# A change to a kernel

A Trainium2 kernel in raw Bass. Each change is traced through the code before it is run; then its result is given, and at the end why.

## The inputs

From the reference program:

~~~python
kernel_name = 'mk_adj_resnorm_d4_adj_r2_ca4e2f'
~~~

The reference program's inputs, by name, type and shape:

~~~text
x: float32 [1354, 256]
adj: float32 [1354, 1354]
L0_gnn_weight: float32 [256, 256]
L1_gnn_W_sa: float32 [256, 256]
L1_gnn_a_sa: float32 [1, 512]
L1_gnn_W_gcnb: float32 [256, 256]
L1_gnn_b_gcnb: float32 [256]
L1_gnn_Wa: float32 [1, 512]
L1_gnn_ba: float32 [1]
L1_gnn_Wb: float32 [1, 512]
L1_gnn_bb: float32 [1]
L2_gnn_W: float32 [256, 256]
L2_gnn_b: float32 [256]
L3_gnn_W_stack: float32 [2, 256, 512]
~~~

## The kernel

This version passes the check below. Parts that the changes do not touch are left out, as marked.

~~~python
# ... lines 1 to 4 stand in the diff
BF16 = mybir.dt.bfloat16
F32R = mybir.dt.float32r
ALU = mybir.AluOpType
ACT = mybir.ActivationFunctionType
AX = mybir.AxisListType
P = 128
BANK = 512
LN_EPS = 1e-5
ATTN_EPS = 1e-5
SLOPE = 0.01
# ... lines 15 to 17 left out
        self.sem = sem
class Own:
    def __init__(self, eng, sem):
        self.eng, self.sem, self.n = eng, sem, 0
# ... lines 22 to 25 left out
    def link(self, ins):
        self.eng.wait_ge(self.sem, self.mark(ins))
def gnn_stack(nc, x, adj, w0, w_sa, a_sa, w_gcn, b_gcn, wa, ba, wb, bb, w2, b2, w3, out):
    N, D = x.shape
    T = -(-N // P)
    FULL = N // P
    TAIL = N - FULL * P
    NP = T * P
    KD = D // P
    assert D == 2 * P and T - FULL == 1 and w3.shape[0] == 2
    CH = [(c, min(c + BANK, N)) for c in range(0, N, BANK)]
    NC = len(CH)
    EB = BANK // P
    BANKS_T = -(-T // EB)
    RING = 4
    MASKS = 6
    PARTS = 3
    XW = [6, 7, 3, 4, 5, 6]
    QB = [(0, 1), (2, 3), (5, 0), (0, 1), (0, 1), (2, 3)]
    SB = [0, 1, 4]
    G = 2 * NC
# ... lines 47 to 56 stand in the diff
        return g * EB, min(g * EB + EB, T)
    ctx = ExitStack()
    with ctx:
        ctx.enter_context(nc.allow_non_contiguous_dma(reason="weight vectors as columns"))
        def sb(name, shape, dt=F32):
            return ctx.enter_context(nc.sbuf_tensor(name, shape, dt))
        def sem(name):
            return Count(ctx.enter_context(nc.semaphore(name)))
        adjT = sb("adjT", [P, T, NP])
        x_all = sb("x_all", [P, T, D])
        xs = sb("xs", [P, 2, D])
        vbuf = sb("vbuf", [P, 4, D])
        ident = sb("ident", [P, P])
# ... lines 70 to 74 left out
        def early(name, offset, shape):
            return nc.alloc_sbuf_tensor_at(name, shape, F32, offset=old_base + offset)
# ... lines 77 to 85 left out
        W3_base = nc.sbuf_base - 16 * KD * D
# ... lines 87 to 108 left out
        rden = sb("rden", [P, G, EB])
# ... lines 110 to 114 left out
        SLOT = T * D * 4
# ... lines 116 to 122 left out
        at_w = at_g + 2 * NP * 2
# ... lines 124 to 126 left out
        def at(name, offset, shape, dt=F32):
            return nc.alloc_sbuf_tensor_at(name, shape, dt, offset=base + offset)
# ... lines 129 to 136 left out
        w0s = at("w0s", 13 * LONG + 2 * KB, [P, KD, D], BF16)
        w0neg = at("w0neg", 13 * LONG + 3 * KB, [P, KD, D], BF16)
        w0T = at("w0T", 13 * LONG + 4 * KB, [P, KD, D], BF16)
        a_b = at("a_b", 14 * LONG, [P, 2 * D])
        Ub = at("Ub", 14 * LONG + 8 * D, [P, 2, KD, P])
        eb = at("eb", at_e, [P, RING, NP])
        xhl = at("xhl", at_e, [P, T, 2, D], F32R)
        zT = at("zT", at_z, [P, KD, NP])
        bias2 = at("bias2", at_z, [P, T, D])
        rows2 = at("rows2", at_h, [P, 2, NP])
        hT = at("hT", at_h, [P, KD, NP])
        cT = at("cT", at_h, [P, KD, NP])
        xb = at("xb", at_x, [P, T, D])
        xp5 = at("xp5", at_p, [P, T, D])
        nslb = at("nslb", at_n, [P, NP])
        esumb = at("esumb", at_s, [P, NP])
        mask_at = [at_m + b * LONG for b in range(3)] + [at_n, at_g, at_s]
        maskT = [at(f"maskT{b}", o, [P, NP], F32R) for b, o in enumerate(mask_at)]
        signs = at("signs", at_g, [P, 2, NP], BF16)
        M3 = at("M3", at_w, [P, 2, KD, D])
        W3T = at("W3T", at_e + 3 * LONG + 8 * D, [P, 2, KD, D])
        Wh = [at("Wh0", 0, [P, T, D]), at("Wh1", at_h, [P, T, D])]
        xT = [at("xT0", SLOT, [P, KD, NP]), at("xT1", at_z, [P, KD, NP])]
        QT = at("QT", at_x, [P, KD, NP])
# ... lines 161 to 168 stand in the diff
        def bankb(b):
            return psum[:, b, :].bitcast(BF16)
        adj_in = [sem("adj_in_0"), sem("adj_in_1"), sem("adj_in_2")]
        adj_in_tail = sem("adj_in_tail")
        rows2_in = [sem("rows2_in_even"), sem("rows2_in_odd")]
# ... lines 174 to 203 left out
        class Ready:
            xT_ready, proj_ready = sem("mean_xT_ready"), sem("mean_proj_ready")
        C = Ready
        q_done, qT_ready, s_done, st_ready, rm_step = sem("q_done"), sem("qT_ready"), sem("s_done"), sem("st_ready"), sem("rm_step")
        max_turned, negmax_ready, dgm_ready, max_ready = (
# ... lines 209 to 215 stand in the diff
        NG = Norm("gat")
        block = ctx.enter_context(nc.Block())
        def chunk(g):
            c0, c1 = CH[g % NC]
            return c0, c1, c1 - c0
# ... lines 221 to 228 stand in the diff
        def tiles_to(g):
            return sum(len(tiles(n)) for n in range(g))
        @block.sync
        def _(sp):
            def load_rows(i):
# ... lines 234 to 237 left out
            for g in range(BANKS_T):
                t0, t1 = grp(g)
                t1 = min(t1, FULL)
                sp.dma_start(x_all[:, t0:t1, :], x[t0 * P:t1 * P, :].rearrange("(t p) d -> p t d", p=P)).then_inc(x_in[g].sem, 16)
            sp.wait_ge(pads_zero.sem, 1)
            sp.dma_start(x_all[0:64, FULL, :], x[FULL * P:FULL * P + 64, :]).then_inc(x_in[BANKS_T - 1].sem, 16)
            sp.dma_start(x_all[64:TAIL, FULL, :], x[FULL * P + 64:N, :]).then_inc(x_in[BANKS_T - 1].sem, 16)
# ... lines 245 to 270 left out
        def _(pool):
            nc.gpsimd.memset(ident[:, :], 0.0).then_inc(pool_chain.sem, 1)
# ... lines 273 to 292 left out
            def rsqrt(nm, i):
                r = kk(i)
                pool.wait_ge(nm.var_ready.sem, i + 1)
                nc.gpsimd.tensor_tensor(rstd[0:r, i % 4, :], veps[0:r, i % 4, :], nhalf[0:r, :], ALU.pow)\
                    .then_inc(nm.rstd_ready.sem, 1)
            for i in range(T):
                rsqrt(NA, i)
            for i in range(T):
                r = kk(i)
                pool.wait_ge(NA.x_ready.sem, T)
                nc.gpsimd.tensor_scalar(xp5[0:r, i, :], x_all[0:r, i, :], 0.5, 1.0, ALU.add, ALU.mult).then_inc(xp5_ready.sem, 1)
# ... lines 304 to 312 left out
            def low_half(i):
                r = kk(i)
                pool.wait_ge(xh_ready.sem, i + 1)
                nc.gpsimd.tensor_tensor(xhl[0:r, i, 1, :], x_all[0:r, i, :], xhl[0:r, i, 0, :], ALU.subtract)\
                    .then_inc(xl_ready.sem, 1)
            def add_bias2(i):
                r = kk(i)
                pool.wait_ge(b2_scaled.sem, i + 1)
                nc.gpsimd.tensor_tensor(bias2[0:r, i, :], bias2[0:r, i, :], x_all[0:r, i, :], ALU.add).then_inc(xb2_ready.sem, 1)
            for i in range(T):
                rsqrt(NB, i)
                low_half(i)
                add_bias2(i)
            for i in range(T):
                rsqrt(NM, i)
            def add_probs(g, j):
                r, w = kk(j), chunk(g)[2]
                e = es[:, g % 2, 0:w]
                pool.wait_ge(prob_ready.sem, g * T + j + 1)
                if j == 0:
                    if g >= 2:
                        pool.wait_ge(gat_den.sem, g - 1)
                    nc.gpsimd.tensor_copy(e, buf(g)[:, 0, 0:w]).then_inc(es_added.sem, 1)
                else:
# ... lines 337 to 352 stand in the diff
            own = Own(act, act_own.sem)
            act.dma_start(w0n[:, :, :], w0.rearrange("(k p) d -> p k d", p=P)).then_inc(w0_in.sem, 16)
            def adj_evac(i):
                if i >= PARTS:
                    act.wait_ge(agga_done.sem, i - PARTS + 1)
                for g in range(BANKS_T):
                    k0, k1 = grp(g)
                    act.wait_ge(adjT_turned.sem, i * BANKS_T + g + 1)
                    src = bank((i % 2) * BANKS_T + g, 0, (k1 - k0) * P).rearrange("p (k n) -> p k n", n=P)
                    nc.scalar.activation(adjT[:, k0:k1, i * P:(i + 1) * P], src, ACT.Copy)
                    nc.scalar.activation(hi[:, i % PARTS, k0:k1, :], src, ACT.Copy).then_inc(adjT_banks_read.sem, 1)
# ... lines 364 to 367 left out
            nc.scalar.activation(w0T[:, :, :], bankb(7)[:, 0:KD * D].rearrange("p (k n) -> p k n", k=KD),
                                 ACT.Copy).then_inc(w0T_ready.sem, 1)
            for g in range(BANKS_T):
                t0, t1 = grp(g)
                act.wait_ge(pos_ps.sem, g + 1)
                nc.scalar.activation(posT[:, :, t0 * P:t1 * P],
                                     bankb(3 + g).rearrange("p (k n) -> p k n", k=KD)[:, :, 0:(t1 - t0) * P],
                                     ACT.Copy).then_inc(posT_ready.sem, 1)
            for i in range(1, T):
                adj_evac(i)
            def degree(n, rows, src, dst):
                act.wait_ge(act_own.sem, own.mark(nc.scalar.activation(signs[0:rows, n % 2, 0:N], src, ACT.Sign)))
# ... lines 380 to 392 left out
            for i in range(T):
# ... lines 394 to 397 left out
                nc.scalar.activation(dg[0:r, i % 4, :], ident[0:r, :], ACT.Copy, scale=nsl[0:r, i:i + 1]).then_inc(dg_ready.sem, 1)
            for c, (c0, c1) in enumerate(CH):
                act.wait_ge(dg_used.sem, -(-c1 // P))
                nc.scalar.activation(nslb[:, c0:c1], bank(6 + c % 2, 0, c1 - c0), ACT.Copy).then_inc(nslb_ready.sem, 1)
# ... lines 402 to 407 left out
            for c, (c0, c1) in enumerate(CH):
                for m in range(KD):
                    act.wait_ge(z_done.sem, c * KD + m + 1)
                    nc.scalar.activation(zT[:, m, c0:c1], bank(c * KD + m, 0, c1 - c0), ACT.Copy).then_inc(zT_ready.sem, 1)
# ... lines 412 to 424 left out
            for c, (c0, c1) in enumerate(CH):
                for m in range(KD):
                    act.wait_ge(h_done.sem, c * KD + m + 1)
                    nc.scalar.activation(hT[:, m, c0:c1], bank(c * KD + m, 0, c1 - c0), ACT.Copy).then_inc(hT_ready.sem, 1)
            def w3T_evac(l):
                if l == 1:
                    act.wait_ge(m3_ps.sem, 1)
                for half in range(2):
                    act.wait_ge(w3_turned.sem, 2 * l + half + 1)
                    nc.scalar.activation(W3T[:, half, :, :], bank(half).rearrange("p (k n) -> p k n", k=KD),
                                         ACT.Copy).then_inc(w3T_ready.sem, 1)
            def m3_evac(l):
                act.wait_ge(m3_ps.sem, l + 1)
                nc.scalar.activation(M3[:, l, :, :], bank(2).rearrange("p (k n) -> p k n", k=KD),
                                     ACT.Copy).then_inc(m3_ready.sem, 1)
            def gate(i):
                r = kk(i)
                act.wait_ge(gate_in.sem, i + 1)
                nc.scalar.activation(vbuf[0:r, i % 4, :], vbuf[0:r, i % 4, :], ACT.Tanh, scale=0.5).then_inc(gate_ready.sem, 1)
            def high_half(i):
                r = kk(i)
                act.wait_ge(NB.x_ready.sem, i + 1)
                nc.scalar.activation(xhl[0:r, i, 0, :], x_all[0:r, i, :], ACT.Copy).then_inc(xh_ready.sem, 1)
            def scale_b2(i):
# ... lines 449 to 452 left out
                nc.scalar.activation(bias2[0:r, i, :], b2b[0:r, :], ACT.Copy, scale=brow[0:r, i:i + 1]).then_inc(b2_scaled.sem, 1)
# ... lines 454 to 464 left out
            for c, (c0, c1) in enumerate(CH):
                for m in range(KD):
                    act.wait_ge(c_done.sem, c * KD + m + 1)
                    nc.scalar.activation(cT[:, m, c0:c1], bank(c * KD + m, 0, c1 - c0), ACT.Copy).then_inc(cT_ready.sem, 1)
            def xT_evac(i):
                r = kk(i)
                act.wait_ge(c_turned.sem, i + 1)
                nc.scalar.activation(xT[0][:, :, i * P:i * P + r], bank(2 + i % 2, 0, KD * P)
                                     .rearrange("p (k n) -> p k n", k=KD)[:, :, 0:r], ACT.Copy).then_inc(C.xT_ready.sem, 1)
            def wh_evac(i):
                r = kk(i)
                act.wait_ge(wh_done.sem, i + 1)
                nc.scalar.activation(Wh[0][0:r, i, :], psum[0:r, 5, 0:D], ACT.Copy).then_inc(C.proj_ready.sem, 1)
            def q_evac(g):
                c0, c1, w = chunk(g)
                for m in range(KD):
                    act.wait_ge(q_done.sem, g * KD + m + 1)
                    nc.scalar.activation(QT[:, m, c0:c1], bank(QB[g][m], 0, w), ACT.Copy).then_inc(qT_ready.sem, 1)
            def st_copy(g, j):
                r, w = kk(j), chunk(g)[2]
                n = g * T + j
                act.wait_ge(rm_step.sem, n + 1)
                if j == 0 and g >= 2:
                    act.wait_ge(sum_done.sem, min(g - 1, NC))
                if j == 0 and g == G - 1:
                    act.wait_ge(xT1_ready.sem, NC)
                nc.scalar.activation(buf(g)[0:r, j, 0:w], psum[0:r, SB[n % 3], 0:w], ACT.Copy).then_inc(st_ready.sem, 1)
            def max_diag(g):
                act.wait_ge(negmax_ready.sem, g + 1)
                if g >= 1:
                    act.wait_ge(max_ready.sem, g)
                for n, i in enumerate(tiles(g)):
                    r = kk(i)
                    nc.scalar.activation(dg[0:r, n, :], ident[0:r, :], ACT.Copy, scale=negmax[0:r, n:n + 1]).then_inc(dgm_ready.sem, 1)
            def exp_probs(g, j):
                r, w = kk(j), chunk(g)[2]
                act.wait_ge(sub_done.sem, g * T + j + 1)
                nc.scalar.activation(buf(g)[0:r, j, 0:w], buf(g)[0:r, j, 0:w], ACT.Exp).then_inc(prob_ready.sem, 1)
            def wh1_evac(i):
                r = kk(i)
                act.wait_ge(wh1_done.sem, i + 1)
                nc.scalar.activation(Wh[1][0:r, i, :], psum[0:r, WB[i], 0:D], ACT.Copy).then_inc(wh1_ready.sem, 1)
            def den_diag(g):
                act.wait_ge(rden_ready.sem, g + 1)
                if g >= 1:
                    act.wait_ge(rden_spread.sem, g)
                for n, i in enumerate(tiles(g)):
                    r = kk(i)
                    nc.scalar.activation(dgd[0:r, n, :], ident[0:r, :], ACT.Copy, scale=rden[0:r, g, n:n + 1]).then_inc(dgd_ready.sem, 1)
            def rdb_evac(g):
                w = chunk(g)[2]
                act.wait_ge(rden_spread.sem, g + 1)
                if g >= 1:
                    act.wait_ge(gat_read.sem, g)
# ... lines 519 to 543 stand in the diff
                    exp_probs(g, s + 2)
            def turnover(g, last):
                exp_probs(g + 1, 0)
                exp_probs(g + 1, 1)
                den_diag(g)
                for s in range(last):
                    both(g + 1, s)
                    if s == 1:
                        rdb_evac(g)
# ... lines 553 to 556 left out
            max_diag(1)
            turnover(0, T)
            max_diag(2)
            q_evac(3)
            turnover(1, CROSS)
            exp_probs(2, T - 1)
            q_evac(4)
            den_diag(2)
            wh1_evac(0)
            wh1_evac(1)
            rdb_evac(2)
            for i in range(2, CROSS):
                wh1_evac(i)
            for j in range(CROSS, T):
                st_copy(3, j)
            q_evac(5)
            max_diag(3)
            wh1_evac(CROSS)
            wh1_evac(CROSS + 1)
            exp_probs(3, 0)
# ... lines 577 to 599 stand in the diff
            own.link(nc.vector.memset(x_all[:, FULL, :], 0.0))
            nc.vector.memset(adj_rows[:, :, N:NP], 0.0).then_inc(pads_zero.sem, 1)
            nc.vector.memset(rdeg[:, :], 0.0)
            nc.vector.memset(attraw[:, :, :], 0.0)
            nc.vector.memset(xdot[:, :, :], 0.0)
            own.link(nc.vector.memset(Ub[:, :, :, :], 0.0))
            dve.wait_ge(w0_in.sem, 16)
            own.link(nc.vector.tensor_scalar(w0neg[:, :, :], w0n[:, :, :], 0.0, None, ALU.is_lt))
# ... lines 608 to 617 left out
            def positive(g):
                t0, t1 = grp(g)
                dve.wait_ge(x_in[g].sem, 48 if g == BANKS_T - 1 else 16)
                nc.vector.tensor_scalar(pos[:, t0:t1, :], x_all[:, t0:t1, :], 0.0, None, ALU.is_gt).then_inc(pos_ready.sem, 1)
# ... lines 622 to 642 left out
            def norm_stats(nm, i, v):
                r = kk(i)
                own.link(nc.vector.bn_stats(stats[0:r, i % 4, :], v))
                nc.vector.memset(idle[:, :], 0.0)
                own.link(nc.vector.bn_aggr(mv[0:r, i % 4, :], stats[0:r, i % 4, :]))
                nc.vector.tensor_scalar(veps[0:r, i % 4, :], mv[0:r, i % 4, 1:2], LN_EPS, None, ALU.add).then_inc(nm.var_ready.sem, 1)
            def norm_apply(nm, i, v):
                r = kk(i)
                dve.wait_ge(nm.rstd_ready.sem, i + 1)
                nc.vector.tensor_scalar(x_all[0:r, i, :], v, mv[0:r, i % 4, 0:1], rstd[0:r, i % 4, :], ALU.subtract,
                                        ALU.mult).then_inc(nm.x_ready.sem, 1)
# ... lines 654 to 660 left out
            def dot(n, i, vec, dst):
# ... lines 662 to 664 left out
                nc.vector.tensor_tensor_reduce(out=dots[0:r, n % 2, :], in0=x_all[0:r, i, :], in1=vec[0:r, :], scale=1.0, scalar=0.0,
                                               op0=ALU.mult, op1=ALU.add, accum_out=dst[0:r, :]).then_inc(dots_done.sem, 1)
# ... lines 667 to 669 left out
            for i in range(T):
                finish_a(i)
                if i == 0:
                    dve.wait_ge(ubc_ps.sem, 1)
                    nc.vector.tensor_copy(ubc[:, :, :], bank(7).rearrange("p (h n) -> p h n", h=2)).then_inc(ubc_ready.sem, 1)
# ... lines 675 to 686 left out
            def scores(j):
# ... lines 688 to 693 left out
                if j == 0:
                    dve.wait_ge(nslb_ready.sem, NC)
# ... lines 696 to 753 left out
            def attn_sum(i):
                r = kk(i)
                dve.wait_ge(hp_done.sem, i + 1)
                nc.vector.scalar_tensor_tensor(out=vbuf[0:r, i % 4, :], in0=psum[0:r, 6 + i % 2, 0:D], scalar=coef[0:r, i:i + 1],
                                               in1=xb[0:r, i, :], op0=ALU.mult, op1=ALU.add).then_inc(gate_in.sem, 1)
# ... lines 759 to 799 left out
            def max_reduce(g):
# ... lines 801 to 806 left out
                if len(whole) < len(tiles(g)):
                    n = len(whole)
                    last = nc.vector.tensor_reduce(negmax[0:TAIL, n:n + 1], psum[0:TAIL, 6, n * P:(n + 1) * P], AX.X, ALU.max, negate=True)
                last.then_inc(negmax_ready.sem, 1)
            def soft_step(g, j):
                c0, c1, w = chunk(g)
                if j < T:
# ... lines 814 to 816 left out
                    dve.wait_ge(st_ready.sem, g * T + j + 1)
                    nc.vector.tensor_tensor(buf(g)[0:r, j, 0:w], buf(g)[0:r, j, 0:w], psum[0:r, 7, 0:w], ALU.add).then_inc(sub_done.sem, 1)
                if j >= 2:
                    r = kk(j - 2)
                    dve.wait_ge(es_added.sem, g * T + j - 1)
                    nc.vector.tensor_tensor(buf(g)[0:r, j - 2, 0:w], buf(g)[0:r, j - 2, 0:w], adjT[0:r, j - 2, c0:c1], ALU.mult)\
                        .then_inc(pt_ready.sem, 1)
            def rden_cols(g):
                dve.wait_ge(gat_den.sem, g + 1)
                whole = [n for n in tiles(g) if kk(n) == P]
                n = len(whole)
                last = nc.vector.reciprocal(rden[:, g, 0:n], bank(6, 0, n))
                if n < len(tiles(g)):
                    last = nc.vector.reciprocal(rden[0:TAIL, g, n:n + 1], psum[0:TAIL, 6, n:n + 1])
                last.then_inc(rden_ready.sem, 1)
# ... lines 832 to 874 stand in the diff
            def finish_out(i):
                r = kk(i)
                if i >= 2:
                    dve.wait_ge(out_done[i % 2].sem, 16 * (i // 2))
                dve.wait_ge(NG.rstd_ready.sem, i + 1)
                nc.vector.tensor_scalar(xs[0:r, i % 2, :], vbuf[0:r, i % 4, :], mv[0:r, i % 4, 0:1], rstd[0:r, i % 4, :], ALU.subtract,
                                        ALU.mult).then_inc(out_ready.sem, 1)
# ... lines 882 to 887 left out
            def turnover(g, last):
                soft_step(g + 1, 0)
                soft_step(g + 1, 1)
                rden_cols(g)
                for s in range(last):
                    both(g + 1, s)
                    if s == 1:
                        scale_t(g)
                    if s == 2:
                        add_t(g)
                        leaky_t(g)
# ... lines 899 to 905 left out
            turnover(1, CROSS)
            for s in range(CROSS + 2, T + 2):
                soft_step(2, s)
            rden_cols(2)
            scale_t(2)
            add_t(2)
            leaky_t(2)
            for j in range(CROSS, T):
# ... lines 914 to 917 left out
            for s in range(T):
                both(3, s)
            max_reduce(4)
            soft_step(4, 0)
# ... lines 922 to 955 stand in the diff
            def adj_turn(i):
                if i == FULL:
                    pe.wait_ge(adj_in_tail.sem, 32)
                else:
                    pe.wait_ge(adj_in[i % 3].sem, 16 * (i // 3 + 1))
                for g in range(BANKS_T):
# ... lines 962 to 966 left out
                    for k in range(k0, k1):
                        last = nc.tensor.transpose(bank((i % 2) * BANKS_T + g, (k - k0) * P, (k - k0 + 1) * P),
                                                   adj_rows[:, i % 3, k * P:(k + 1) * P], ident[:, :])
# ... lines 970 to 1042 left out
            def spread_left(c):
                c0, c1 = CH[c]
# ... lines 1045 to 1078 left out
            def z_proj(i):
                r = kk(i)
                if i == 0:
                    pe.wait_ge(nslb_ready.sem, NC)
                    pe.wait_ge(zT_ready.sem, NC * KD)
# ... lines 1084 to 1103 left out
            def h_proj(i):
                r = kk(i)
                pe.wait_ge(hT_ready.sem, KD * ((i * P) // BANK + 1))
# ... lines 1107 to 1114 left out
            def c_part(j):
# ... lines 1116 to 1118 left out
                if j == 0:
                    pe.wait_ge(hT_ready.sem, NC * KD)
# ... lines 1121 to 1164 left out
            def c_proj(i):
                r = kk(i)
                pe.wait_ge(cT_ready.sem, KD * ((i * P) // BANK + 1))
# ... lines 1168 to 1175 left out
            def turn_mean(i):
# ... lines 1177 to 1180 left out
                if i == 0:
                    pe.wait_ge(cT_ready.sem, NC * KD)
# ... lines 1183 to 1194 left out
            def q_mul(g):
                l = g // NC
                c0, c1, w = chunk(g)
                if l == 0:
                    pe.wait_ge(C.xT_ready.sem, tiles(g)[-1] + 1)
                else:
                    pe.wait_ge(xT1_ready.sem, g - NC + 1)
                if g == 0:
                    pe.wait_ge(cT_ready.sem, NC * KD)
                if g == 1:
                    pe.wait_ge(C.xT_ready.sem, T)
                if g == 2:
                    pe.wait_ge(C.proj_ready.sem, T)
                    pe.wait_ge(st_ready.sem, T - 1)
                if g == 3:
                    pe.wait_ge(st_ready.sem, NC * T)
                if g == 4:
                    pe.wait_ge(st_ready.sem, NC * T + CROSS)
                if g == 5:
                    pe.wait_ge(gat_read.sem, NC)
# ... lines 1215 to 1219 left out
            def s_tile(g, j):
                l, r, n = g // NC, kk(j), g * T + j
                c0, c1, w = chunk(g)
                if j == 0:
                    pe.wait_ge(qT_ready.sem, KD * (g + 1))
                if l == 0:
                    pe.wait_ge(C.xT_ready.sem, j + 1)
                else:
                    pe.wait_ge(xT1_ready.sem, (j * P) // BANK + 1)
                if n >= 3:
                    pe.wait_ge(st_ready.sem, n - 2)
                if g == 1 and j == 1:
                    pe.wait_ge(qT_ready.sem, KD * 3)
                if g == NC and j == CROSS + 1:
                    pe.wait_ge(qT_ready.sem, KD * 5)
                for k in range(KD):
                    last = nc.tensor.matmul(psum[0:r, SB[n % 3], 0:w], xT[l][:, k, j * P:j * P + r], QT[:, k, c0:c1],
                                            start=(k == 0), stop=(k == KD - 1))
                last.then_inc(s_done.sem, 1)
            def max_turn(g):
                pe.wait_ge(rm_step.sem, T * (g + 1))
                if g >= 1:
                    pe.wait_ge(negmax_ready.sem, g)
                if g == 0:
                    pe.wait_ge(NM.var_ready.sem, T)
# ... lines 1245 to 1251 stand in the diff
                last.then_inc(max_turned.sem, 1)
            def max_spread(g):
                if g >= 1:
                    pe.wait_ge(sub_done.sem, T * g)
                    if g == NC:
                        pe.wait_ge(wh1_ready.sem, CROSS)
                else:
                    pe.wait_ge(NM.var_ready.sem, T)
                for n, i in enumerate(tiles(g)):
                    r = kk(i)
                    pe.wait_ge(dgm_ready.sem, tiles_to(g) + n + 1)
                    last = nc.tensor.matmul(bank(7, n * P, n * P + r), ones[0:r, :], dg[0:r, n, 0:r], start=True, stop=True)
                last.then_inc(max_ready.sem, 1)
            def sum_t(g, j):
                r, w = kk(j), chunk(g)[2]
                pe.wait_ge(pt_ready.sem, g * T + j + 1)
                if j == 0:
                    if g >= 1:
                        pe.wait_ge(gat_read.sem, g)
# ... lines 1271 to 1283 stand in the diff
            def den(g):
# ... lines 1285 to 1291 stand in the diff
                last.then_inc(gat_den.sem, 1)
            def spread_rden(g):
                for n, i in enumerate(tiles(g)):
                    r = kk(i)
                    pe.wait_ge(dgd_ready.sem, tiles_to(g) + n + 1)
                    last = nc.tensor.matmul(bank(6, n * P, n * P + r), ones[0:r, :], dgd[0:r, n, 0:r], start=True, stop=True)
                last.then_inc(rden_spread.sem, 1)
            def wh1(i):
                r = kk(i)
                pe.wait_ge(xT1_ready.sem, (i * P) // BANK + 1)
                if i >= 2:
                    pe.wait_ge(wh1_ready.sem, i - 1)
                else:
                    pe.wait_ge(qT_ready.sem, KD * NC)
                    pe.wait_ge(sub_done.sem, NC * T)
                if WB[i] == 6:
                    pe.wait_ge(negmax_ready.sem, NC + 1)
                for k in range(KD):
                    last = nc.tensor.matmul(psum[0:r, WB[i], 0:D], xT[1][:, k, i * P:i * P + r], W3[:, 1, k, 0:D],
                                            start=(k == 0), stop=(k == KD - 1))
                last.then_inc(wh1_done.sem, 1)
# ... lines 1313 to 1349 stand in the diff
                if s < T:
                    turn_mean(s)
                if s + 4 < T:
                    c_proj(s + 4)
# ... lines 1354 to 1357 left out
                if s >= 7:
                    s_tile(0, s - 7)
            for j in range(T - 6, T):
                s_tile(0, j)
# ... lines 1362 to 1364 left out
            s_tile(1, 0)
            max_spread(0)
            for s in range(1, LEAD_S):
                s_tile(1, s)
            for j in range(T):
                sum_t(0, j)
                if j + LEAD_S < T:
                    s_tile(1, j + LEAD_S)
# ... lines 1373 to 1381 left out
            for j in range(T):
# ... lines 1383 to 1387 left out
                if j == T - 2:
                    max_spread(2)
                    q_mul(3)
            den(1)
            for s in range(LEAD_S):
                s_tile(3, s)
                if s == 1:
                    spread_rden(1)
            for j in range(T):
                sum_t(2, j)
                if 2 <= j < CROSS - LEAD_S + 2:
                    s_tile(3, j + LEAD_S - 2)
            den(2)
            q_mul(4)
            wh1(0)
            spread_rden(2)
            for i in range(1, CROSS):
                wh1(i)
            for j in range(CROSS, T):
                s_tile(3, j)
            q_mul(5)
            max_turn(3)
            wh1(CROSS)
            wh1(CROSS + 1)
# ... lines 1412 to 1454 stand in the diff
    import numpy as _np
    import concourse.bacc as _bacc
    from concourse import mybir as _mybir
    from concourse.bass_utils import run_bass_kernel_spmd as _run
# ... lines 1459 to 1468 left out
~~~

## The check

Each version is built for the chip and then run in the instruction-level simulator with its race detector on. The run must end, and the outputs must be finite and agree with the reference within bounds. A version can fail by a data race, a semaphore race, a deadlock, NaN or inf, wrong values, a read of memory that it has not written, or a refusal by the build. The simulator fills memory that was never written with NaN and refuses most reads of bytes that still belong to an earlier tile. The race detector takes semaphore waits and drains, with what follows from them, as order. Queue order serves between TensorE's matmuls and transposes, except in the row-tile case below; on another engine it does not order a compute instruction's write after an earlier compute instruction's read, whatever the distance. It also counts as data races, when nothing orders them, two engines on one PSUM bank and 32-partition quadrant, reads included; two matmuls from different row tiles of one tiling mode into one bank and quadrant; and two Pool instructions in which different Q7 cores both read or both write the same 16 partitions, the cores being counted from each operand's start partition. A wait on an engine's compute instruction covers its earlier compute instructions. Most reads of SBUF or PSUM bytes last written under another tensor's name are refused, padding included.

## Change 1, to the kernel above

~~~diff
--- before.py
+++ after.py
@@ -1,4 +1,5 @@
 from contextlib import ExitStack
+from functools import partial
 import concourse.bass as bass
 from concourse import mybir
 F32 = mybir.dt.float32
@@ -47,10 +48,9 @@
     LEAD_S = 4
     CROSS = 2 * EB
     WB = [5, 7, 5, 7, 5, 7, 5, 7, 5, 6, 5]
-    FIN = {5: 0, 7: 1, 9: 2, 10: 3}
-    AB = [2, 2, 2, 2, 0]
-    LB = [2, 3, 7]
-    YB = [5, 4]
+    XB = [5, 2, 3]
+    FIN4 = {0: 0, 4: 1, 8: 2}
+    FIN5 = {0: 3, 5: 4, 10: 5}
     def kk(k):
         return P if k < FULL else TAIL
     def grp(g):
@@ -161,8 +161,8 @@
         ST = [at("ST0", at_p, [P, T, BANK]), at("ST1", at_m, [P, T, BANK]), at("ST2", 0, [P, T, BANK])]
         rdb = nc.alloc_sbuf_tensor_at("rdb", [P, BANK], F32, offset=dots_base)
         dgd = nc.alloc_sbuf_tensor_at("dgd", [P, EB, P], F32, offset=W2_base)
-        x1n = nc.alloc_sbuf_tensor_at("x1n", [P, T - CROSS, D], F32, offset=W3_base)
-        tmp2 = nc.alloc_sbuf_tensor_at("tmp2", [P, KD, BANK], F32, offset=W3_base + 4 * D * EB)
+        x1a = nc.alloc_sbuf_tensor_at("x1a", [P, CROSS, D], F32, offset=W3_base)
+        x1b = at("x1b", at_w, [P, T - CROSS, D])
         psum = ctx.enter_context(nc.psum_tensor("psum", [P, 8, BANK], F32))
         def bank(b, lo_=0, hi_=BANK):
             return psum[:, b, lo_:hi_]
@@ -209,7 +209,7 @@
             sem("max_turned"), sem("negmax_ready"), sem("dgm_ready"), sem("max_ready"))
         sub_done, prob_ready, es_added, pt_ready = sem("sub_done"), sem("prob_ready"), sem("es_added"), sem("pt_ready")
         sum_done, gat_den, gat_read, xT1_ready = sem("sum_done"), sem("gat_den"), sem("gat_read"), sem("xT1_ready")
-        t_ready, yT_ready, y_turned, y_read = sem("t_ready"), sem("yT_ready"), sem("y_turned"), sem("y_read")
+        t_ready = sem("t_ready")
         rden_ready, dgd_ready, rden_spread, rdb_ready = sem("rden_ready"), sem("dgd_ready"), sem("rden_spread"), sem("rdb_ready")
         wh1_done, wh1_ready, x1_turned, x1n_ready, out_ready = (
             sem("wh1_done"), sem("wh1_ready"), sem("x1_turned"), sem("x1n_ready"), sem("out_ready"))
@@ -221,8 +221,9 @@
         def buf(g):
             return ST[2] if g == G - 1 else ST[g % 2]
         def sums_of(g):
-            t = tmp2 if g >= NC else vbuf[:, :, :].rearrange("p (k a) n -> p k (a n)", k=KD)
-            return t[:, :, 0:chunk(g)[2]]
+            return vbuf[:, :, :].rearrange("p (k a) n -> p k (a n)", k=KD)[:, :, 0:chunk(g)[2]]
+        def x1n(i):
+            return x1a[:, i, :] if i < CROSS else x1b[:, i - CROSS, :]
         def tiles(g):
             c0, c1, _ = chunk(g)
             return range(c0 // P, -(-c1 // P))
@@ -337,16 +338,18 @@
                     pool.wait_ge(es_added.sem, g * T + j)
                     nc.gpsimd.tensor_tensor(es[0:r, g % 2, 0:w], es[0:r, g % 2, 0:w], buf(g)[0:r, j, 0:w], ALU.add)\
                         .then_inc(es_added.sem, 1)
-            for g in range(G - 1):
+            for g in range(NC + 1):
                 for j in range(T):
                     add_probs(g, j)
             for j in range(T):
-                add_probs(G - 1, j)
-                if j in FIN:
-                    rsqrt(NG, FIN[j])
-            for i in range(len(FIN), CROSS):
-                rsqrt(NG, i)
-            for i in range(CROSS, T):
+                add_probs(4, j)
+                if j - 2 in FIN4:
+                    rsqrt(NG, FIN4[j - 2])
+            for j in range(T):
+                add_probs(5, j)
+                if j in FIN5:
+                    rsqrt(NG, FIN5[j])
+            for i in range(len(FIN4) + len(FIN5), T):
                 rsqrt(NG, i)
         @block.scalar
         def _(act):
@@ -519,25 +522,11 @@
                 nc.scalar.activation(rdb[:, 0:w], bank(6, 0, w), ACT.Copy).then_inc(rdb_ready.sem, 1)
             def x1_copy(i):
                 r = kk(i)
-                act.wait_ge(x1_turned.sem, i - CROSS + 1)
-                if i == CROSS:
+                act.wait_ge(x1_turned.sem, i + 1)
+                if i == 0:
                     act.wait_ge(wh1_done.sem, T)
-                nc.scalar.activation(x1n[0:r, i - CROSS, :], psum[0:r, 5, 0:D], ACT.Copy)\
-                    .then_inc(x1n_ready.sem, 1)
-            for s in range(T + 1):
-                if s < T:
-                    xT_evac(s)
-                if s >= 1:
-                    wh_evac(s - 1)
-                if s == 6:
-                    q_evac(0)
-                if s >= 7:
-                    st_copy(0, s - 7)
-            for j in range(T - 6, T):
-                st_copy(0, j)
-            q_evac(1)
-            max_diag(0)
-            q_evac(2)
+                    act.wait_ge(qT_ready.sem, KD * G)
+                nc.scalar.activation(x1n(i)[0:r, :], psum[0:r, XB[i % 3], 0:D], ACT.Copy).then_inc(x1n_ready.sem, 1)
             def both(g, s):
                 st_copy(g + 1, s)
                 if s + 2 < T:
@@ -577,23 +566,19 @@
             exp_probs(3, 1)
             for s in range(T):
                 both(3, s)
-                if s == 1:
+                if s == 0:
                     wh1_evac(T - 1)
-                if 4 <= s < 4 + T - CROSS:
-                    x1_copy(CROSS + s - 4)
+                else:
+                    x1_copy(s - 1)
+            x1_copy(T - 1)
             max_diag(4)
             exp_probs(4, 0)
             exp_probs(4, 1)
             for s in range(T):
                 both(4, s)
-                if s == CROSS:
-                    den_diag(3)
-            rdb_evac(3)
             max_diag(5)
             for j in range(T):
                 exp_probs(5, j)
-            den_diag(4)
-            rdb_evac(4)
         @block.vector
         def _(dve):
             own = Own(dve, dve_own.sem)
@@ -832,43 +817,34 @@
             def scale_t(g):
                 w = chunk(g)[2]
                 t = sums_of(g)
-                if g > NC:
-                    dve.wait_ge(yT_ready.sem, g - NC)
-                elif g >= 1:
+                if g >= 1:
                     dve.wait_ge(xT1_ready.sem, g)
                 dve.wait_ge(rdb_ready.sem, g + 1)
                 dve.wait_ge(sum_done.sem, g + 1)
-                nc.vector.tensor_tensor(t, psum[:, AB[g]:AB[g] + KD, 0:w], rdb[:, 0:w].unsqueeze(1).to_broadcast([P, KD, w]), ALU.mult)\
+                nc.vector.tensor_tensor(t, psum[:, 2:2 + KD, 0:w], rdb[:, 0:w].unsqueeze(1).to_broadcast([P, KD, w]), ALU.mult)\
                     .then_inc(gat_read.sem, 1)
             def add_t(g):
                 c0, c1, _ = chunk(g)
                 dve.wait_ge(gat_read.sem, g + 1)
-                nc.vector.tensor_tensor(sums_of(g), sums_of(g), xT[g // NC][:, :, c0:c1], ALU.add).then_inc(t_ready.sem, 1)
+                nc.vector.tensor_tensor(sums_of(g), sums_of(g), xT[0][:, :, c0:c1], ALU.add).then_inc(t_ready.sem, 1)
             def leaky_t(g):
                 c0, c1, _ = chunk(g)
                 t = sums_of(g)
                 dve.wait_ge(t_ready.sem, g + 1)
-                if g >= NC:
-                    nc.vector.scalar_tensor_tensor(out=QT[:, :, c0:c1], in0=t, scalar=SLOPE, in1=t, op0=ALU.mult, op1=ALU.max)\
-                        .then_inc(yT_ready.sem, 1)
-                else:
-                    nc.vector.scalar_tensor_tensor(out=xT[1][:, :, c0:c1], in0=t, scalar=SLOPE, in1=t, op0=ALU.mult, op1=ALU.max)\
-                        .then_inc(xT1_ready.sem, 1)
-            def finish_y(i):
-                r = kk(i)
+                nc.vector.scalar_tensor_tensor(out=xT[1][:, :, c0:c1], in0=t, scalar=SLOPE, in1=t, op0=ALU.mult, op1=ALU.max)\
+                    .then_inc(xT1_ready.sem, 1)
+            def finish_n(i):
+                r, g = kk(i), NC + (i * P) // BANK
+                n = i - tiles(g)[0]
                 v = vbuf[0:r, i % 4, :]
-                dve.wait_ge(y_turned.sem, i + 1)
-                nc.vector.tensor_tensor(v, psum[0:r, YB[i % 2], 0:D], x_all[0:r, i, :], ALU.add)\
-                    .then_inc(y_read.sem, 1)
-                dve.wait_ge(y_read.sem, i + 1)
-                norm_stats(NG, i, v)
-            def finish_n(i):
-                r, n = kk(i), i - CROSS
-                v = vbuf[0:r, i % 4, :]
-                dve.wait_ge(x1n_ready.sem, n + 1)
-                dve.wait_ge(sum_done.sem, G + n)
-                own.link(nc.vector.scalar_tensor_tensor(out=v, in0=psum[0:r, LB[n], 0:D], scalar=rden[0:r, G - 1, n:n + 1],
-                                                        in1=x1n[0:r, n, :], op0=ALU.mult, op1=ALU.add))
+                if n == 0:
+                    rden_cols(g)
+                    dve.wait_ge(rden_ready.sem, g + 1)
+                dve.wait_ge(x1n_ready.sem, i + 1)
+                dve.wait_ge(sum_done.sem, NC + i + 1)
+                nc.vector.scalar_tensor_tensor(out=v, in0=psum[0:r, 2 + i % 2, 0:D], scalar=rden[0:r, g, n:n + 1],
+                                               in1=x1n(i)[0:r, :], op0=ALU.mult, op1=ALU.add).then_inc(gat_read.sem, 1)
+                dve.wait_ge(gat_read.sem, NC + i + 1)
                 own.link(nc.vector.scalar_tensor_tensor(out=v, in0=v, scalar=SLOPE, in1=v, op0=ALU.mult, op1=ALU.max))
                 own.link(nc.vector.tensor_tensor(v, v, x_all[0:r, i, :], ALU.add))
                 norm_stats(NG, i, v)
@@ -922,34 +898,23 @@
             soft_step(4, 1)
             for s in range(T):
                 both(4, s)
-                if s == CROSS:
-                    rden_cols(3)
-            scale_t(3)
+                if s in FIN4:
+                    finish_n(FIN4[s])
+                if s - 1 in FIN4:
+                    finish_out(FIN4[s - 1])
             max_reduce(5)
-            add_t(3)
-            leaky_t(3)
             for s in range(T + 2):
                 soft_step(5, s)
-                if s in FIN:
-                    finish_y(FIN[s])
-                if s - 1 in FIN:
-                    finish_out(FIN[s - 1])
-            rden_cols(4)
-            scale_t(4)
-            add_t(4)
-            leaky_t(4)
-            for i in range(len(FIN), CROSS):
-                finish_y(i)
-                if i > len(FIN):
+                if s in FIN5:
+                    finish_n(FIN5[s])
+                if s - 1 in FIN5:
+                    finish_out(FIN5[s - 1])
+            first = len(FIN4) + len(FIN5)
+            for i in range(first, T):
+                finish_n(i)
+                if i > first:
                     finish_out(i - 1)
-            finish_out(CROSS - 1)
-            rden_cols(5)
-            dve.wait_ge(rden_ready.sem, G)
-            finish_n(CROSS)
-            for i in range(CROSS, T):
-                if i + 1 < T:
-                    finish_n(i + 1)
-                finish_out(i)
+            finish_out(T - 1)
         @block.tensor
         def _(pe):
             pe.wait_ge(ident_ready.sem, 2)
@@ -1245,7 +1210,9 @@
                 if g == NC + 1:
                     pe.wait_ge(wh1_ready.sem, T)
                 if g >= 2:
-                    pe.wait_ge(rdb_ready.sem, [1, 3, 3, 4][g - 2])
+                    pe.wait_ge(rdb_ready.sem, 1 if g == 2 else NC)
+                if g == G - 1:
+                    pe.wait_ge(rden_ready.sem, NC + 1)
                 for n, i in enumerate(tiles(g)):
                     r = kk(i)
                     last = nc.tensor.transpose(psum[0:r, 6, n * P:(n + 1) * P], rm[:, g % 2, n * P:n * P + r], ident[:, :])
@@ -1271,13 +1238,8 @@
                     else:
                         pe.wait_ge(C.proj_ready.sem, T)
                         pe.wait_ge(qT_ready.sem, KD * 2)
-                    if g == NC:
-                        pe.wait_ge(qT_ready.sem, KD * G)
-                        pe.wait_ge(wh1_ready.sem, T)
-                    if g == G - 2:
-                        pe.wait_ge(st_ready.sem, G * T - 1)
                 for m in range(KD):
-                    last = nc.tensor.matmul(bank(AB[g] + m, 0, w), Wh[g // NC][0:r, j, m * P:(m + 1) * P], buf(g)[0:r, j, 0:w],
+                    last = nc.tensor.matmul(bank(2 + m, 0, w), Wh[0][0:r, j, m * P:(m + 1) * P], buf(g)[0:r, j, 0:w],
                                             start=(j == 0), stop=(j == T - 1))
                 if j == T - 1:
                     last.then_inc(sum_done.sem, 1)
@@ -1285,7 +1247,9 @@
                 pe.wait_ge(es_added.sem, T * (g + 1))
                 pe.wait_ge(negmax_ready.sem, [2, 3, 3, 5, 6, 6][g])
                 if g >= 1:
-                    pe.wait_ge(rdb_ready.sem, g)
+                    pe.wait_ge(rdb_ready.sem, min(g, NC))
+                if g > NC:
+                    pe.wait_ge(rden_ready.sem, g)
                 for n, i in enumerate(tiles(g)):
                     r = kk(i)
                     last = nc.tensor.matmul(psum[0:r, 6, n:n + 1], es[:, g % 2, n * P:n * P + r], ones[:, 0:1], start=True, stop=True)
@@ -1313,37 +1277,31 @@
             def turn_x1(i):
                 r = kk(i)
                 pe.wait_ge(xT1_ready.sem, NC)
-                pe.wait_ge(wh1_ready.sem, T)
-                if i > CROSS:
-                    pe.wait_ge(x1n_ready.sem, i - CROSS)
+                if i == 0:
+                    pe.wait_ge(wh1_ready.sem, T)
+                    pe.wait_ge(qT_ready.sem, KD * G)
+                if i >= 3:
+                    pe.wait_ge(x1n_ready.sem, i - 2)
                 for k in range(KD):
-                    last = nc.tensor.transpose(psum[0:r, 5, k * P:(k + 1) * P],
+                    last = nc.tensor.transpose(psum[0:r, XB[i % 3], k * P:(k + 1) * P],
                                                xT[1][:, k, i * P:i * P + r], ident[:, :])
                 last.then_inc(x1_turned.sem, 1)
-            def turn_y(i):
-                r = kk(i)
-                pe.wait_ge(yT_ready.sem, (i * P) // BANK + 1)
-                if i < 2:
-                    pe.wait_ge(x1n_ready.sem, T - CROSS)
-                    pe.wait_ge(st_ready.sem, G * T)
-                else:
-                    pe.wait_ge(y_read.sem, i - 1)
-                for k in range(KD):
-                    last = nc.tensor.transpose(psum[0:r, YB[i % 2], k * P:(k + 1) * P],
-                                               QT[:, k, i * P:i * P + r], ident[:, :])
-                last.then_inc(y_turned.sem, 1)
-            def sum_last(j):
-                q = kk(j)
-                pe.wait_ge(pt_ready.sem, (G - 1) * T + j + 1)
-                if j == 0:
-                    pe.wait_ge(gat_read.sem, G - 2)
-                    pe.wait_ge(sub_done.sem, G * T)
-                for n, i in enumerate(range(CROSS, T)):
-                    r = kk(i)
-                    last = nc.tensor.matmul(psum[0:r, LB[n], 0:D], buf(G - 1)[0:q, j, n * P:n * P + r], Wh[1][0:q, j, :],
+            def sum_n(i, between):
+                r, g = kk(i), NC + (i * P) // BANK
+                n = i - tiles(g)[0]
+                pe.wait_ge(gat_read.sem, NC + max(i - 1, 0))
+                if i == 0:
+                    pe.wait_ge(x1n_ready.sem, T)
+                for j in range(T):
+                    q = kk(j)
+                    if n == 0:
+                        pe.wait_ge(pt_ready.sem, g * T + j + 1)
+                    last = nc.tensor.matmul(psum[0:r, 2 + i % 2, 0:D], buf(g)[0:q, j, n * P:n * P + r], Wh[1][0:q, j, :],
                                             start=(j == 0), stop=(j == T - 1))
                     if j == T - 1:
                         last.then_inc(sum_done.sem, 1)
+                    if j in between:
+                        between[j]()
             for i in range(4):
                 c_proj(i)
             for s in range(T + 1):
@@ -1412,43 +1370,26 @@
             max_spread(3)
             for j in range(T):
                 s_tile(4, j)
-                if j == 1:
+                if j == 0:
                     wh1(T - 1)
-                if 3 <= j < 3 + T - CROSS:
-                    turn_x1(CROSS + j - 3)
-            sum_t(3, 0)
+                else:
+                    turn_x1(j - 1)
+            turn_x1(T - 1)
             max_turn(4)
-            sum_t(3, 1)
-            sum_t(3, 2)
+            sum_n(0, {})
             max_spread(4)
-            for j in range(3, T):
-                sum_t(3, j)
-                s_tile(5, j - 3)
             den(3)
-            for j in range(CROSS, T):
-                s_tile(5, j)
-                if j == CROSS + 1:
-                    spread_rden(3)
-            sum_t(4, 0)
+            for i in range(1, EB):
+                first = 4 * (i - 1)
+                sum_n(i, {j: partial(s_tile, 5, first + n) for n, j in enumerate((1, 4, 7, 10)) if first + n < T})
             max_turn(5)
-            sum_t(4, 1)
-            sum_t(4, 2)
-            max_spread(5)
-            for j in range(3, T):
-                sum_t(4, j)
-                if j in (5, 6):
-                    turn_y(2 * j - 10)
-                    turn_y(2 * j - 9)
+            sum_n(4, {5: partial(max_spread, 5)})
             den(4)
-            for j in range(T):
-                sum_last(j)
-                if j == 1:
-                    spread_rden(4)
-                if j in (6, 8):
-                    turn_y(j - 2)
-                    turn_y(j - 1)
-                if j == 9:
-                    den(5)
+            for i in range(5, CROSS):
+                sum_n(i, {})
+            den(5)
+            for i in range(CROSS, T):
+                sum_n(i, {})
 _INS = ['x', 'adj', 'L0_gnn_weight', 'L1_gnn_W_sa', 'L1_gnn_a_sa', 'L1_gnn_W_gcnb', 'L1_gnn_b_gcnb', 'L1_gnn_Wa',
         'L1_gnn_ba', 'L1_gnn_Wb', 'L1_gnn_bb', 'L2_gnn_W', 'L2_gnn_b', 'L3_gnn_W_stack']
 def kernel(**inputs):
~~~

### Trace

1. The diff, in order.
 - Import of `partial`.
 - `FIN`, `AB`, `LB`, `YB` go; `XB = [5, 2, 3]`, `FIN4`, `FIN5` come.
 - `x1n`, `tmp2` tensors become `x1a` at `W3_base` and `x1b` at `at_w`.
 - Semaphores `yT_ready`, `y_turned`, `y_read` go; `t_ready` stays.
 - `sums_of` always uses `vbuf`; `x1n(i)` picks x1a or x1b.
 - Pool: groups 4 and 5 interleave `rsqrt(NG, ..)` by `FIN4` and `FIN5`.
 - ACT: `x1_copy` rewritten for all T tiles; in the same hunk fourteen lines of calls disappear.
 - ACT tail: `x1_copy(s - 1)` in the `both(3, s)` loop; `den_diag` and `rdb_evac` for 3 and 4 go.
 - DVE: `scale_t`, `add_t`, `leaky_t` are for layer 0 only; `finish_n` works per tile from bank `2 + i % 2`; the tail is rebuilt.
 - PE: `max_turn`, `den` waits; `sum_t` fixed to banks 2 and 3; `turn_x1` over three banks; `sum_n` replaces `sum_last` and `turn_y`; the tail is rebuilt.

2. Constants. `EB = 4`, `CROSS = 8`, and `WB` has 11 entries, so T = 11. `YB`, `AB` and `max_turn`'s list fit NC = 3, G = 6, with chunk tiles 0..3, 4..7, 8..10.

3. Tensors. `x1a` takes 8 * 256 * 4 = 8192 bytes per partition. `W3_base = nc.sbuf_base - 16 * KD * D` reserves 16 * 2 * 256 = 8192, so it fits exactly. `x1b` takes 3 * 1024 = 3072 bytes, while `M3` at the same offset takes 2 * 2 * 256 * 4 = 4096. The new end is inside the old one. The bytes that `x1n(i)` reads are written by `x1_copy(i)` under the same names.

4. Is W3 still being read when `x1_copy(0)` overwrites it? `wh1` is a reader of it. The copy waits `wh1_done >= T` and `qT_ready >= KD * G = 12`. The twelfth qT evacuation follows the last q matmul. The overwrite is ordered if both counts can be reached; the second is taken up in step 6.

5. The ACT hunk, `-519,25 +522,11`. Before, after `x1_copy`'s body, stood `for s in range(T + 1):` with `xT_evac(s)`, `wh_evac(s - 1)`, `q_evac(0)` at s == 6 and `st_copy(0, s - 7)`; then `for j in range(T - 6, T): st_copy(0, j)`, `q_evac(1)`, `max_diag(0)`, `q_evac(2)`. All fourteen lines carry a minus. The plus lines are only the new waits and the activation of `x1_copy`; next comes the context `def both(g, s):`. The header counts agree: 3 context, 2 new, 1 context, 2 new, 3 context make 11.

6. Are these calls put back elsewhere? In the added ACT lines the calls are `x1_copy`, and the kept ones `both`, `exp_probs`, `max_diag(4)`, `max_diag(5)`, `wh1_evac`. None is `xT_evac`, `wh_evac`, `q_evac(0..2)`, `st_copy(0, ..)` or `max_diag(0)`. Lines 553 to 556 are left out, but they are unchanged, and stood after the removed calls in the passing version. Printed `q_evac` calls that remain are 3, 4 and 5: `qT_ready` gains 3 * KD = 6 instead of 12. `C.xT_ready` is incremented only in `xT_evac`, `C.proj_ready` only in `wh_evac`, as far as lines are printed.

7. Who waits on these? On PE, `q_mul(0)` has `pe.wait_ge(C.xT_ready.sem, tiles(g)[-1] + 1)`, that is 4. `s_tile(0, 0)` has `pe.wait_ge(qT_ready.sem, KD * (g + 1))` = 2 and `pe.wait_ge(C.xT_ready.sem, j + 1)` = 1. The loop `for s in range(T + 1)` on PE with `turn_mean(s)`, `c_proj(s + 4)` and `s_tile(0, s - 7)` is kept. With `C.xT_ready` at 0, PE stops no later than its first `s_tile(0, 0)` at s = 7. `turn_mean` at i >= 2 reuses bank 2 + i % 2, and its guarding wait is in left-out lines 1177 to 1180, so the exact earlier stopping place is not shown.

8. Can another engine release PE? The increment would have to come from ACT. ACT goes from its last `cT` evacuation into what was the code after `q_evac(2)`. `exp_probs(0, 0)` needs `sub_done >= 1`, and `st_copy(1, 0)` needs `rm_step >= 12`. On DVE, `soft_step(0, 0)` waits `st_ready >= 1`, and `st_ready` comes from `st_copy` alone. `st_copy(0, ..)` is gone, and group 1 needs a reduction of group 0 first. ACT waits for DVE, DVE for ACT's `st_ready`, PE for ACT's `C.xT_ready`. Pool stands in `add_probs(0, 0)` on `prob_ready >= 1`. Nobody can move.

9. Does anything fail sooner? Could PE overwrite banks that nobody evacuates, giving a race before the stop? `turn_mean` writes are between TensorE instructions on the same banks, and the PSUM page of the Trainium skill says that matmuls complete in program order. ACT's `cT` evacuations read these banks earlier, but `turn_mean(0)` waits for `cT_ready` at NC * KD, and with no ACT reader of what `turn_mean` writes there is no second engine to conflict. Reads of xT[0] by PE sit behind the failed waits, so no unwritten bytes are read.

10. Does the build object earlier? `xT_evac`, `wh_evac` are now unused functions, legal in Python. The new operands are PSUM reads by VectorE with one PSUM input each: in0 psum bank 2 or 3, scalar `rden` and in1 in SBUF. `turn_x1` writes 256 columns of one bank. Nothing there is refused.

11. The new tail, briefly. `sum_n(i)` for i = 2 waits `gat_read >= NC + 1` = 4, met by `finish_n(0)` at DVE step s = 0 of group 4; `sum_n(3)` waits 5, met by `finish_n(1)` at s = 4, for which `s_tile(5, 4)` was issued inside `sum_n(2)`. `den(4)` and `max_turn(5)` are ordered by `rden_ready >= 4`. `x1_copy`'s `wait_ge(qT_ready.sem, 12)` would stop at 6, a second hang, but the run does not get there.

12. Forecast. The removal in the ACT hunk leaves every layer-0 evacuation uncalled, so PE's waits on `C.xT_ready` and `qT_ready` and DVE's on `st_ready` can never be met, on every schedule. The build should go through and the run should stop with all engines waiting.

Verdict before the run: it deadlocks (chance of passing: 2 in 100).

### Result

The version deadlocked.

~~~text
DeadlockException: Deadlock detected!
simulate(): machine quiescent with 37 timeline(s) still parked — deadlock:
  core 0 I-154: parked on SemWait { wait: SyncWait { sync_type: semaphore, id: 215, ant_name: Some("out_ready"), wait_mode: sem_ge_imm, wait_value: Some(1), wait_reg: None }, receive_overhead_ns: 0 }
  core 0 I-2013: parked on SemWait { wait: SyncWait { sync_type: semaphore, id: 178, ant_name: Some("cp_done"), wait_mode: sem_ge_imm, wait_value: Some(7), wait_reg: None }, receive_overhead_ns: 7 }
  core 0 I-358: parked on SemWait { wait: SyncWait { sync_type: semaphore, id: 144, ant_name: Some("mean_var_ready"), wait_mode: sem_ge_imm, wait_value: Some(7), wait_reg: None }, receive_overhead_ns: 35 }
[cut]
~~~

## Trying a fix

Steps 5 to 8 found it: ACT's layer-0 evacuation calls are gone. `cp_done` at 7 is likely DVE lacking `c_proj(6)`, so PE stopped around `turn_mean(2)`; Pool's `mean_var_ready` at 7 and `out_ready` at 1 follow. The list is cut. The calls must return before `both`.

~~~diff
--- before.py
+++ after.py
@@ -528,4 +528,18 @@
                     act.wait_ge(qT_ready.sem, KD * G)
                 nc.scalar.activation(x1n(i)[0:r, :], psum[0:r, XB[i % 3], 0:D], ACT.Copy).then_inc(x1n_ready.sem, 1)
+            for s in range(T + 1):
+                if s < T:
+                    xT_evac(s)
+                if s >= 1:
+                    wh_evac(s - 1)
+                if s == 6:
+                    q_evac(0)
+                if s >= 7:
+                    st_copy(0, s - 7)
+            for j in range(T - 6, T):
+                st_copy(0, j)
+            q_evac(1)
+            max_diag(0)
+            q_evac(2)
             def both(g, s):
                 st_copy(g + 1, s)
~~~

The calls return in their passing order, so `C.xT_ready` and `C.proj_ready` reach 11 and `qT_ready` reaches 12, which `x1_copy(0)` needs. The new tail now runs for the first time. Its counts close by hand: `sum_n(i)` from i = 2 waits for `finish_n(i - 2)`, and each `den` follows the reads of bank 6. The remaining risk is the place of `x1b` at `at_w`, whose neighbours are left out. Chance of passing: 88 in 100.

The patched version passed the check.

The run confirms that the fourteen restored lines cure the deadlock and that the new tail runs through, with `x1b` at `at_w`; it was not run on a chip. No order is added, no part of the change is given up, and the printed code shows no other place to mend. PE's stop "around `turn_mean(2)`" was a guess at left-out lines. "must return before `both`" is too strict: `def both(g, s):` only defines, so they need only precede the first later call.

## Why change 1 failed

A wait for at least a count is met only if calls that make that many increments still run. The rule comes from the code's semaphore counts and the message. Before the change, the straight-line calls between `x1_copy` and `both` supplied them. A chip would hang too (not run): the Trainium skill's page on debugging hangs names unsatisfiable semaphore waits as a usual cause.

The trace in hindsight. The forecast was right; steps 5 and 6 decided it. Step 8 is false in "Pool stands in `add_probs(0, 0)` on `prob_ready >= 1`": the message shows Pool at `rsqrt(NM, 6)`, before any `add_probs`. Its "DVE for ACT's `st_ready`" is likely false as well, since `cp_done` is still awaited at 7. Step 8's path for ACT also rested on left-out lines. Step 7 rightly left the exact stop open; the result puts it likely between `c_proj(5)` and `c_proj(6)`, at s = 1 or 2. Step 12's "leaves every layer-0 evacuation uncalled" is too wide: the kept `turnover(0, T)` still calls `st_copy(2, ..)` and `rdb_evac(0)`, which ACT never reaches. Step 4's list of W3's readers is not shown in full, since the lines of `turn_w3` and the matmul lines of the projection that `wh_evac` drains are left out. The second hang of step 11, `x1_copy` stopping at `qT_ready` 6 of 12, is gone from the patched version, which calls all six `q_evac`.

To carry over. When a hunk deletes engine calls, as this one did beside a rewritten helper, list every deleted call. For each semaphore that those calls incremented, check that the remaining calls still bring it to the count of every wait that is left, and that they do not themselves stand behind that wait.
